# A change to a kernel

A Trainium2 kernel in raw Bass. Each change is traced through the code before it is run; then its result is given, and at the end why.

## The inputs

The reference program's inputs, by name, type and shape:

~~~text
L0_attn_x: float32 [8, 256, 128]
L0_attn_gamma: float32 [128]
L0_attn_beta: float32 [128]
L0_attn_w_qkv: float32 [384, 128]
L0_ffn_wq: float32 [128, 128]
L0_ffn_wk: float32 [32, 128]
L0_ffn_wv: float32 [32, 128]
L0_ffn_wo: float32 [128, 128]
L0_ffn_q_gain: float32 [16]
L0_ffn_k_gain: float32 [4]
L0_ffn_fc_s1: float32 [8, 128, 64]
L0_ffn_fc_s2: float32 [8, 512, 64]
L0_ffn_fc_mix: float32 [8, 512, 128]
L0_ffn_fc_logits: float32 [8]
L0_ffn_pj_s1: float32 [8, 512, 64]
L0_ffn_pj_s2: float32 [8, 128, 64]
L0_ffn_pj_mix: float32 [8, 128, 512]
L0_ffn_pj_logits: float32 [8]
~~~

## The kernel

This version passes the check below. Parts that the changes do not touch are left out, as marked.

~~~python
from contextlib import ExitStack
import concourse.bass as bass
from concourse import mybir
F32 = mybir.dt.float32
BF16 = mybir.dt.bfloat16
U32 = mybir.dt.uint32
ALU = mybir.AluOpType
ACT = mybir.ActivationFunctionType
AX_X = mybir.AxisListType.X
P = 128
BATCH, SEQ, E = 8, 256, 128
HEADS, KV_HEADS, D = 16, 4, 8
GROUPS, QUADS = 4, 4
STRIP = 32
STRIPS = SEQ // STRIP
STREAMS = 4
TURNS = BATCH // STREAMS
TILES = SEQ // P
NHT = TILES * (HEADS + KV_HEADS)
ROWS = 3 * STRIP
MROWS = ROWS + QUADS
HID, BLK, BANK, TOPK = 512, 64, 8, 2
NB_IN = {"fc": E // BLK, "pj": HID // BLK}
SCALE = float(D) ** -0.5
# ... lines 25 to 27 left out
for _name, _width in (("ident", P), ("perm", P), ("mask_s", STRIP), ("mask_st", STRIP), ("quad", QUADS),
                      ("ones_bd", STRIP), ("negsel", P), ("cos", TILES * D), ("sin", TILES * D), ("ones", BLK)):
# ... lines 30 to 38 left out
def prob_units():
    units = []
    for a, b in ((0, None), (1, 7), (2, 6), (3, 5)):
        for g in (0, 2):
            unit = [(a, g, 2, 0)]
            if b is not None:
                unit.append((b, g, 2, 2 * (SEQ - STRIP * a)))
            units.append(unit)
    units.append([(4, 0, 4, 0)])
    return units
S_UNITS, P_UNITS = score_units(), prob_units()
NS, NP = len(S_UNITS), len(P_UNITS)
# ... lines 51 to 57 stand in the diff
          (3, "dve", "low"), (4, "sp", "rows_low"), (7, "dve", "bd_q"), (8, "dve", "bd_k0"), (9, "dve", "bd_k1")]
CHAINS = {
    "front": [(0, "sp", "load"), (2, "dve", "ln_stats"), (2, "pool", "ln_root"), (3, "dve", "ln_out"), (3, "pe", "tr"),
              (4, "dve", "xt"), (4, "pe", "proj"), (5, "pe", "proj_v"), (6, "act", "vbd")]
             + [(5 + t, e, s) for t, e, s in _SPLIT],
    "middle": [(0, "pe", "perm"), (1, "dve", "residual"), (1, "dve", "ln_stats"), (1, "pool", "ln_root"), (2, "dve", "ln_out"),
               (2, "act", "squares"), (3, "dve", "rms_var"), (3, "pool", "rms_root"), (4, "dve", "rms_hat"), (4, "pe", "tr"),
               (5, "act", "xt"), (5, "pe", "proj_tok"), (6, "act", "tok_copy"), (6, "pe", "proj_v"), (7, "act", "vbd"),
               (7, "dve", "head_sums"), (7, "pool", "head_root"), (11, "dve", "head_norm"), (11, "pool", "rope_cos"),
               (12, "dve", "rope_sin"), (12, "pool", "rope_add"), (13, "pe", "tr_qk")]
              + [(14 + t, e, s) for t, e, s in _SPLIT],
    "end": [(0, "pe", "wo"), (1, "dve", "residual"), (1, "act", "squares"), (1, "pool", "sum2"), (2, "dve", "rms_var"),
            (2, "pool", "rms_root"), (3, "dve", "rms_hat"), (3, "pe", "tr"), (4, "act", "xt"), (4, "pe", "fc0"),
            (5, "act", "relu0"), (5, "pool", "square0"), (5, "pe", "fc1"), (6, "act", "relu1"), (6, "pool", "square1"),
            (7, "pe", "pj"), (8, "dve", "last_sum"), (8, "dve", "ln_stats"), (8, "pool", "ln_root"), (9, "dve", "ln_out"),
            (10, "sp", "store")],
    "fold": [(0, "pe", "s1_tr"), (1, "dve", "s1_copy")]
            + [(m + t, e, f"{s}{m}") for m in range(2 * TOPK) for t, e, s in ((1, "pe", "mix"), (2, "act", "copy_a"), (2, "dve", "copy_b"), (3, "sp", "roll"))]
            + [(7, "pe", "fold_fc"), (9, "pe", "fold_pj"), (10, "dve", "fold_copy")],
# ... lines 77 to 89 stand in the diff
            self.count[step, key] = taken[step]
            if step in FRONT_STEPS:
# ... lines 92 to 104 stand in the diff
    return SEQ - STRIP * s
def build(nc, io, out):
    with ExitStack() as ctx:
        def sb(name, shape, dt=F32):
            return ctx.enter_context(nc.sbuf_tensor(name, shape, dt))
        def psum(name, shape, dt=F32):
            return ctx.enter_context(nc.psum_tensor(name, shape, dt))
        def sem(name):
            return ctx.enter_context(nc.semaphore(name))
        front = psum("front", [P, 2, 512])
        score = psum("score", [P, S_RING, 512])
        score_t = psum("score_t", [P, T_RING, 512])
        pv_bank = psum("pv_bank", [P, 512])
# ... lines 118 to 123 left out
        ident_b = sb("ident_b", [P, P], BF16)
        mask_s = sb("mask_s", [P, STRIP], BF16)
        mask_st = sb("mask_st", [P, STRIP], BF16)
# ... lines 127 to 138 left out
        k_bd = [[sb(f"k_bd{q}_{n}", [MROWS, GROUPS * STRIPS, P], BF16) for n in range(2)] for q in range(STREAMS)]
        v_bd = [sb(f"v_bd{q}", [P, STRIPS, GROUPS, STRIP]) for q in range(STREAMS)]
        def per_stream(name, shape, dt=F32):
            return [sb(f"{name}{q}", shape, dt) for q in first_streams]
        def streams():
            return {
                "x_in": per_stream("x_in", [P, TILES, E]), "x_hat": per_stream("x_hat", [P, TILES, E]),
                "x1": per_stream("x1_", [P, TILES, E]), "y1": per_stream("y1_", [P, TILES, E]), "x2": per_stream("x2_", [P, TILES, E]),
                "x_t": per_stream("x_t", [P, SEQ]), "y_t": per_stream("y_t", [P, SEQ]),
                "q_rows": per_stream("q_rows", [MROWS, 2, GROUPS, SEQ], BF16),
                "k_rows": per_stream("k_rows", [ROWS, GROUPS, SEQ], BF16),
                "q_bd": per_stream("q_bd", [ROWS, GROUPS * STRIPS, P], BF16),
# ... lines 151 to 155 left out
        S = streams()
        parts = sb("parts", [P, 3, 2 * SEQ], BF16)
        qk_res = sb("qk_res", [P, 2 * SEQ])
        k_rows_p1 = sb("k_rows_p1", [ROWS, GROUPS, SEQ], BF16)
# ... lines 160 to 183 left out
        x_in, x_hat, x1, y1, x2, x_t, y_t = (S[n] for n in ("x_in", "x_hat", "x1", "y1", "x2", "x_t", "y_t"))
        q_rows, k_rows, q_bd = (S[n] for n in ("q_rows", "k_rows", "q_bd"))
# ... lines 186 to 193 left out
        mx = sb("mx", [P, GROUPS, STRIPS])
        mx_parts = sb("mx_parts", [P, 2, GROUPS * STRIPS], BF16)
        mx_t = sb("mx_t", [2 * GROUPS * STRIPS, P], BF16)
        probs = sb("probs", [P, P_RING, 512])
        rden = sb("rden", [P, SEQ])
# ... lines 199 to 214 left out
        loaded = [tsem(f"loaded{q}") for q in range(STREAMS)]
# ... lines 216 to 218 left out
        s_done, s_read, m_ready, m_in = (tsem(n) for n in ("s_done", "s_read", "m_ready", "m_in"))
        t_done, p_ready, pv_done, y_ready = (tsem(n) for n in ("t_done", "p_ready", "pv_done", "y_ready"))
        dve_order = tsem("dve_order")
        def flat(tile):
            return tile[:].rearrange("p t e -> p (t e)")
        def source(key):
            return "proj" if key[0] == "front" else "tr_qk"
        members = []
        def sync_setup(sp):
# ... lines 228 to 242 left out
            for w, kind in enumerate(("fc", "pj")):
                for k in range(TOPK):
                    idx = sp.value_load(top_i[0:1, w, k:k + 1], min_val=0, max_val=BANK - 1)
                    members.append(idx)
                    if kind == "fc":
# ... lines 248 to 259 left out
        def sync_setup_end(sp):
            sp.wait_ge(b16_ready, 1)
            for q in range(STREAMS):
                for n in range(2):
                    src = negsel[ROWS:MROWS, :].rearrange("p (o n) -> p o n", o=1).to_broadcast([QUADS, GROUPS * STRIPS, P])
                    sp.dma_start(k_bd[q][n][ROWS:MROWS, :, :], src).then_inc(neg_in, 16)
            sp.wait_ge(neg_in, 16 * 2 * STREAMS)
        def pool_setup(pool):
            nc.gpsimd.memset(minus_half[:], -0.5).then_inc(pool_set, 1)
            for q in range(STREAMS):
                nc.gpsimd.memset(v_bd[q][:], 0.0).then_inc(pool_set, 1)
            pool.wait_ge(pool_set, 1 + STREAMS)
        def scalar_setup(act):
            act.wait_ge(coef_done, 1)
            nc.scalar.activation(coef_tmp[:, 1, :], coef_tmp[:, 0, :], ACT.Exp).then_inc(exp_done, 1)
            act.wait_ge(pool_set, 1 + STREAMS)
        def vector_setup(dve):
            n_chain = [0]
            def link(ins):
                n_chain[0] += 1
                ins.then_inc(set_chain, 1)
                dve.wait_ge(set_chain, n_chain[0])
# ... lines 282 to 288 left out
            nc.vector.tensor_tensor(coef_tmp[:, 0, :], top_v[:, :, 1], top_v[:, :, 0], ALU.subtract).then_inc(coef_done, 1)
            dve.wait_ge(exp_done, 1)
            link(nc.vector.tensor_scalar(coef_tmp[:, 2, :], coef_tmp[:, 1, :], 1.0, None, ALU.add))
            link(nc.vector.reciprocal(coef[:, :, 0], coef_tmp[:, 2, :]))
            nc.vector.tensor_tensor(coef[:, :, 1], coef[:, :, 0], coef_tmp[:, 1, :], ALU.mult).then_inc(coef_done, 1)
            dve.wait_ge(cst_in, 16)
            nc.vector.tensor_copy(ident_b[:], const("ident"))
# ... lines 296 to 300 left out
            tr = front[:, 0, :].rearrange("p (s n) -> p s n", s=4)
# ... lines 302 to 308 left out
        def vector_fold(dve, step):
            if step == "s1_copy":
                dve.wait_ge(w_tr, 1)
                nc.vector.tensor_copy(wqk_t[:, 0:P], score[:, 0, 0:128])
                nc.vector.tensor_copy(wqk_t[:, P:P + 32], score[:, 0, 128:160])
                for g in range(GROUPS):
                    nc.vector.tensor_copy(wv_t[1][:].rearrange("p (j g c) -> p j g c", j=4, g=4)[:, :, g, :],
                                          score[:, 0, 160:192].rearrange("p (j c) -> p j c", j=4))
                nc.vector.tensor_copy(wo_t[:], score[:, 0, 256:384]).then_inc(w_ready, 1)
                dve.wait_ge(coefp_done, 1)
                nc.vector.tensor_copy(coef_b[:], score_t[0:BLK, 2, 0:4]).then_inc(coefb_done, 1)
                dve.wait_ge(s1_tr, 1)
                for k in range(TOPK):
                    nc.vector.tensor_copy(fc_s1_t[k][:], pv_bank[0:BLK, k * P:(k + 1) * P])
                    ins = nc.vector.tensor_copy(pj_s1_t[k][:], score_t[0:BLK, k, :])
                ins.then_inc(s1_ready, 1)
                dve.wait_ge(coefb_done, 1)
            elif step == "fold_copy":
                dve.wait_ge(folded, 2)
                nc.vector.tensor_copy(w_fc[:], score_t[:, 2, :])
                nc.vector.tensor_copy(w_pj[:].rearrange("p t n -> p (t n)"), pv_bank[:]).then_inc(fold_read, 1)
# ... lines 330 to 337 left out
                for at, h, src in ((0, HEADS, gain_in[:, 0:HEADS]), (TILES * HEADS, KV_HEADS, gain_in[:, HEADS:])):
                    ins = nc.vector.tensor_copy(gain[:, at:at + TILES * h].rearrange("p (t h) -> p t h", t=TILES),
                                                src.rearrange("p (o h) -> p o h", o=1).to_broadcast([P, TILES, h]))
                ins.then_inc(fold_read, 1)
                dve.wait_ge(fold_read, 2)
            else:
# ... lines 344 to 347 left out
                for rep in range(2):
                    ins = nc.vector.tensor_scalar(twice_at(m, 1, rep), mixed_at(m, 1), coef_b[:, m:m + 1], None, ALU.mult)
                ins.then_inc(read_b, 1)
        def scalar_fold(act, step):
# ... lines 352 to 356 left out
            for rep in range(2):
                ins = nc.scalar.activation(twice_at(m, 0, rep), mixed_at(m, 0), ACT.Copy, scale=coef_b[:, m:m + 1])
            ins.then_inc(read_a, 1)
# ... lines 360 to 367 left out
        def mix_bank(m, half):
            return (score if m % 2 == 0 else score_t)[0:BLK, half, :]
# ... lines 370 to 377 left out
        def tensor_setup(pe):
# ... lines 379 to 381 left out
            for s in range(3):
                mm = pe.transpose(front[:, 0, s * P:(s + 1) * P], w_raw[:, s, :], ident)
            mm.then_inc(wqkv_tr, 1)
            pe.wait_ge(coef_done, 2)
            pe.matmul(score_t[0:BLK, 2, 0:4], const("ones")[0:1, :], coef[:].rearrange("p a b -> p (a b)"),
                      start=True, stop=True).then_inc(coefp_done, 1)
            pe.wait_ge(w_in, 64)
            pe.transpose(score[:, 0, 0:128], w_raw[:, 3, :], ident)
            pe.transpose(score[:, 0, 128:192], wkv_raw[:], ident[0:64, 0:64])
            pe.wait_ge(wo_ready, 1)
            pe.transpose(score[:, 0, 256:384], wo_perm[:], ident).then_inc(w_tr, 1)
            pe.wait_ge(w_ready, 1)
        def tensor_fold(pe, step):
            ident = const("ident")
            if step == "s1_tr":
                pe.wait_ge(bank_in, 16 * 12)
                for k in range(TOPK):
                    pe.transpose(pv_bank[0:BLK, k * P:(k + 1) * P], fc_s1_sb[k][:], ident)
                    for t in range(4):
                        mm = pe.transpose(score_t[0:BLK, k, t * P:(t + 1) * P], pj_s1_sb[k][:, t, :], ident)
                mm.then_inc(s1_tr, 1)
            elif step == "fold_fc":
                pe.wait_ge(coefb_done, 1)
                for k in range(TOPK):
                    pe.wait_ge(roll_in[k], 16)
                    for g in range(2):
                        mm = pe.matmul(score_t[BLK * g:BLK * g + BLK, 2, :], fc_s1_t[k][:, BLK * g:BLK * g + BLK],
                                       rolled[k][:, g * 512:(g + 1) * 512], start=(k == 0), stop=(k == 1), skip_group_check=True)
                mm.then_inc(folded, 1)
            elif step == "fold_pj":
                for k in range(TOPK):
                    pe.wait_ge(roll_in[2 + k], 16)
                    for g in range(8):
                        t, h = divmod(g, 2)
                        mm = pe.matmul(pv_bank[BLK * h:BLK * h + BLK, t * P:(t + 1) * P],
# ... lines 417 to 419 left out
            else:
                m = int(step[-1])
                w, k = divmod(m, TOPK)
# ... lines 423 to 436 left out
                                               fc_s2_sb[k][rows, t, :], start=True, stop=True)
                        else:
                            mm = pe.matmul(mix_bank(m, half)[:, g * BLK:(g + 1) * BLK],
                                           pj_mix_sb[k][rows, :].rearrange("p (d g) -> p g d", g=8)[:, g, :],
                                           pj_s2_sb[k][rows, :], start=True, stop=True)
                mm.then_inc(mixed, 1)
        def sync_program(sp, plan, x_rows, o_rows):
            for tick in range(plan.ticks):
                for step, key in plan.at(tick, "sp"):
                    kind, q = key
                    n = plan.count[step, key]
# ... lines 448 to 456 stand in the diff
                        sp.dma_start(o_rows[q], x2[q][:]).then_inc(stored, 16)
                    else:
                        name, moves = {
                            "rows_high": ("high", ((q_rows, 0, 0, 0), (q_rows, 0, 1, 0), (k_rows, 0, 0, 0), (k_rows, 0, 2, 0))),
                            "rows_mid": ("mid", ((q_rows, 0, 2, 1), (k_rows, 0, 1, 1))),
                            "rows_low": ("low", ((k_rows, 1, 0, 0), (k_rows, 1, 1, 1), (k_rows, 1, 2, 2),
                                                 (q_rows, 1, 0, 2), (q_rows, 1, 1, 1), (q_rows, 1, 2, 0)))}[step]
                        sp.wait_ge(done[name], plan.count[name, key])
                        if step == "rows_low" and n > 1:
                            sp.wait_ge(done["bd_k1"], n - 1)
                        for rows, n_pass, block, part in moves:
                            signal = rows_p1 if n_pass else (rows_q0 if rows is q_rows else rows_k0)
                            at = SEQ if rows is q_rows else 0
                            if rows is q_rows:
                                dst = q_rows[q][:, n_pass]
# ... lines 472 to 484 stand in the diff
                for step, key in plan.at(tick, "pool"):
                    kind, q = key
                    if step == "ln_root":
                        pool.wait_ge(done["ln_stats"], plan.count["ln_stats", key])
                        nc.gpsimd.tensor_tensor(rstd_ln[q][:], var_ln[q][:], minus_half[:, 0:TILES], ALU.pow).then_inc(done[step], 1)
                    elif step == "rms_root":
                        pool.wait_ge(done["rms_var"], plan.count["rms_var", key])
                        nc.gpsimd.tensor_tensor(rstd_rms[q][:], var_rms[q][:], minus_half[:, 0:TILES], ALU.pow).then_inc(done[step], 1)
                    elif step == "head_root":
                        pool.wait_ge(done["head_sums"], plan.count["head_sums", key])
                        nc.gpsimd.tensor_tensor(head_rr[:], head_var[:], minus_half[:], ALU.pow).then_inc(done[step], 1)
                    elif step == "rope_cos":
                        pool.wait_ge(done["head_norm"], plan.count["head_norm", key])
                        nc.gpsimd.tensor_tensor(qk_c[:], qk_n[:], cos_t[:], ALU.mult).then_inc(done[step], 1)
                    elif step == "rope_add":
# ... lines 500 to 504 left out
                        keys = [t[:, SEQ:].rearrange("p (a o c) -> p a o c", o=1, c=D).to_broadcast([P, 2 * QUADS, GROUPS, D]) for t in (qk_c, qk_s)]
                        nc.gpsimd.tensor_tensor(rot[:, 0:SEQ].rearrange("p (a c g) -> p a g c", c=D, g=4), keys[0], keys[1], ALU.add).then_inc(done[step], 1)
# ... lines 507 to 510 left out
                    else:
# ... lines 512 to 514 left out
                        nc.gpsimd.tensor_tensor(hid_t[:, 2 * half:2 * half + 2, :].rearrange("p h n -> p (h n)"), relu[:], relu[:], ALU.mult).then_inc(done[step], 1)
        def scalar_program(act, plan):
            for tick in range(plan.ticks):
                for step, key in plan.at(tick, "act"):
                    kind, q = key
                    n = plan.count[step, key]
                    if kind == "fold":
                        scalar_fold(act, step)
                    elif step == "squares":
                        if kind == "middle":
# ... lines 525 to 534 left out
                    elif step == "xt":
                        bank, use = plan.use["tr", key]
                        act.wait_ge(front_full[bank], use)
                        nc.scalar.activation(x_t[q][:], front[:, bank, 0:SEQ], ACT.Copy).then_inc(front_read[bank], 1)
                    elif step == "tok_copy":
# ... lines 540 to 543 left out
                        nc.scalar.activation(qk_sq[:], front[:, bank, 0:NHT * D], ACT.Square)
                        nc.scalar.activation(qk_tok[:], front[:, bank, 0:NHT * D], ACT.Copy).then_inc(front_read[bank], 1)
                    elif step == "vbd":
                        bank, use = plan.use["proj_v", key]
                        act.wait_ge(front_full[bank], use)
                        for j in range(QUADS):
                            r = slice(STRIP * j, STRIP * j + STRIP)
                            ins = nc.scalar.activation(v_bd[q][r, :, :, D * j:D * j + D],
                                                       front[r, bank, 0:SEQ].rearrange("p (s g c) -> p s g c", g=4, c=D), ACT.Copy)
                        ins.then_inc(front_read[bank], 1)
                    elif step == "high":
# ... lines 555 to 560 left out
                        nc.scalar.activation(parts[:, 0, :], front[:, bank, :], ACT.Copy).then_inc(done[step], 1)
                    elif step == "mid":
                        bank, use = plan.use[source(key), key]
                        act.wait_ge(front_read[bank], use)
                        nc.scalar.activation(parts[:, 1, :], qk_res[:], ACT.Copy).then_inc(done[step], 1)
                    else:
                        half = int(step[-1])
                        bank, use = plan.use[f"fc{half}", key]
                        act.wait_ge(front_full[bank], use)
                        if half:
                            act.wait_ge(done["square0"], n)
# ... lines 572 to 585 stand in the diff
                n_order[0] += 1
                ins.then_inc(dve_order, 1)
                dve.wait_ge(dve_order, n_order[0])
            def step_of(step, key):
                kind, q = key
                if kind == "fold":
                    vector_fold(dve, step)
                elif step == "ln_stats":
                    if kind == "front":
                        dve.wait_ge(loaded[q], 16)
                        src = x_in[q]
                    else:
                        src = x1[q]
                    for t in range(TILES):
                        ins = nc.vector.bn_stats(bn[q][:, t, :], src[:, t, :])
                    link(ins)
                    for t in range(TILES):
                        ins = nc.vector.bn_aggr(mv[q][:, t, :], bn[q][:, t, :])
                    link(ins)
                    nc.vector.tensor_scalar(var_ln[q][:], mv[q][:, :, 1], LN_EPS, None, ALU.add).then_inc(done[step], 1)
                elif step == "ln_out":
                    src, dst = {"front": (x_in, x_hat), "middle": (x1, y1), "end": (x1, x2)}[kind]
                    dve.wait_ge(done["ln_root"], plan.count["ln_root", key])
                    for t in range(TILES):
                        ins = nc.vector.tensor_scalar(dst[q][:, t, :], src[q][:, t, :], mv[q][:, t, 0:1], rstd_ln[q][:, t:t + 1],
                                                      ALU.subtract, ALU.mult)
                    ins.then_inc(done[step], 1)
                elif step == "rms_var":
                    dve.wait_ge(done["squares"], TILES * plan.count["squares", key])
                    nc.vector.tensor_scalar(var_rms[q][:], sumsq[q][:], 1.0 / E, RMS_EPS, ALU.mult, ALU.add).then_inc(done[step], 1)
                elif step == "rms_hat":
                    dve.wait_ge(done["rms_root"], plan.count["rms_root", key])
                    src = y1[q] if kind == "middle" else x2[q]
                    for t in range(TILES):
                        ins = nc.vector.tensor_scalar(x_hat[q][:, t, :], src[:, t, :], rstd_rms[q][:, t:t + 1], None, ALU.mult)
                    ins.then_inc(done[step], 1)
                elif step == "xt":
                    bank, use = plan.use["tr", key]
                    dve.wait_ge(front_full[bank], use)
                    nc.vector.tensor_scalar(x_t[q][:], front[:, bank, 0:SEQ], gamma[:, 0:1], beta[:, 0:1], ALU.mult, ALU.add).then_inc(front_read[bank], 1)
                elif step == "residual":
                    bank, use = plan.use["perm" if kind == "middle" else "wo", key]
                    a, dst = (x_in, x1) if kind == "middle" else (y1, x2)
                    dve.wait_ge(front_full[bank], use)
                    nc.vector.tensor_tensor(flat(dst[q]), flat(a[q]), front[:, bank, 0:SEQ], ALU.add).then_inc(front_read[bank], 1)
                    dve.wait_ge(front_read[bank], use)
                elif step == "last_sum":
# ... lines 633 to 635 left out
                    nc.vector.tensor_tensor(flat(x1[q]), flat(x1[q]), front[:, bank, 0:SEQ], ALU.add).then_inc(front_read[bank], 1)
                    dve.wait_ge(front_read[bank], use)
                elif step == "head_sums":
                    bank, use = plan.use["proj_tok", key]
                    dve.wait_ge(front_read[bank], use)
                    link(nc.vector.tensor_reduce(head_ss[:], qk_sq[:].rearrange("p (a c) -> p a c", c=D), AX_X, ALU.add))
                    nc.vector.tensor_scalar(head_var[:], head_ss[:], 1.0 / D, RMS_EPS, ALU.mult, ALU.add).then_inc(done[step], 1)
                elif step == "head_norm":
                    dve.wait_ge(done["head_root"], plan.count["head_root", key])
                    link(nc.vector.tensor_tensor(head_rg[:], head_rr[:], gain[:], ALU.mult))
                    nc.vector.tensor_tensor(qk_n[:].rearrange("p (a c) -> p a c", c=D), qk_tok[:].rearrange("p (a c) -> p a c", c=D),
                                            head_rg[:].rearrange("p (a o) -> p a o", o=1).to_broadcast([P, NHT, D]), ALU.mult).then_inc(done[step], 1)
                    dve.wait_ge(done[step], plan.count[step, key])
                elif step == "rope_sin":
                    halves = [t[:].rearrange("p (a h c) -> p a h c", h=2, c=4) for t in (qk_s, qk_n, sin_t)]
                    for h in range(2):
                        ins = nc.vector.tensor_tensor(halves[0][:, :, h, :], halves[1][:, :, 1 - h, :], halves[2][:, :, h, :], ALU.mult)
                    ins.then_inc(done[step], 1)
                elif step == "resid":
                    bank, use = plan.use[source(key), key]
                    dve.wait_ge(done["high"], plan.count["high", key])
                    nc.vector.tensor_tensor(qk_res[:], front[:, bank, :], parts[:, 0, :], ALU.subtract).then_inc(front_read[bank], 1)
                elif step == "low":
                    dve.wait_ge(done["mid"], plan.count["mid", key])
                    nc.vector.tensor_tensor(parts[:, 2, :], qk_res[:], parts[:, 1, :], ALU.subtract).then_inc(done[step], 1)
                else:
                    signal, dmas, src, dst = {"bd_q": (rows_q0, 3, q_rows[q][0:ROWS, 0], q_bd[q]),
                                              "bd_k0": (rows_k0, 3, k_rows[q][:], k_bd[q][0]),
                                              "bd_k1": (rows_p1, 6, k_rows_p1[:], k_bd[q][1])}[step]
                    dve.wait_ge(signal, 16 * dmas * plan.count[step, key])
                    for j in range(QUADS):
                        ins = nc.vector.tensor_scalar(dst[0:ROWS, :, STRIP * j:STRIP * j + STRIP],
                                                      src.rearrange("p g (s n) -> p (g s) n", n=STRIP),
                                                      const("quad")[0:ROWS, j:j + 1], None, ALU.mult)
                    ins.then_inc(done[step], 1)
# ... lines 671 to 708 stand in the diff
                    pe.wait_ge(s_read, use - S_RING + 1)
                bank = score[:, use % S_RING, :]
                first = True
                for strip, g0, ng, off in S_UNITS[u]:
                    w = keys_of(strip)
                    for g in range(g0, g0 + ng):
                        at = off + (g - g0) * w
                        pe.matmul(bank[:, at:at + w], q_bd[q][:, g * STRIPS + strip, :], k_rows[q][:, g, 0:w],
                                  start=first, stop=False, skip_group_check=True)
                        first = False
                    dst = bank[:, off:off + ng * w].rearrange("p (g k) -> p g k", g=ng)[:, :, w - STRIP:w]
                    mm = pe.matmul(dst, ident_b[:], mask_s[:].rearrange("p (o k) -> p o k", o=1).to_broadcast([P, ng, STRIP]),
                                   start=False, stop=True, skip_group_check=True)
                mm.then_inc(s_done, 1)
# ... lines 723 to 729 stand in the diff
                    pe.wait_ge(p_ready, n - T_RING + 1)
                bank = score_t[:, n % T_RING, :]
                first = True
                for strip, g0, ng, off in P_UNITS[u]:
                    w = queries_of(strip)
                    for g in range(g0, g0 + ng):
                        at = off + (g - g0) * w
                        for n_pass in range(2):
                            pe.matmul(bank[:, at:at + w], k_bd[q][n_pass][:, g * STRIPS + strip, :], q_rows[q][:, n_pass, g, STRIP * strip:],
                                      start=first, stop=False, skip_group_check=True)
                            first = False
                    dst = bank[:, off:off + ng * w].rearrange("p (g k) -> p g k", g=ng)[:, :, 0:STRIP]
                    mm = pe.matmul(dst, ident_b[:], mask_st[:].rearrange("p (o k) -> p o k", o=1).to_broadcast([P, ng, STRIP]),
                                   start=False, stop=True, skip_group_check=True)
                mm.then_inc(t_done, 1)
            def product(core, pr):
                q = core % STREAMS
                units = [2 * pr, 2 * pr + 1] if pr < 4 else [8]
                pe.wait_ge(p_ready, core * NP + units[-1] + 1)
                if pr == 0:
                    if core:
                        pe.wait_ge(y_ready, core)
                    if made_by(core):
                        bank, use = plan.use["proj_v", made_by(core)]
                        pe.wait_ge(front_read[bank], use)
                for r in range(len(P_UNITS[units[0]])):
                    for kind in range(2):
                        for g in range(GROUPS):
                            u = units[g // 2] if pr < 4 else 8
                            strip, g0, ng, off = P_UNITS[u][r]
                            w = queries_of(strip)
                            at = off + (g - g0) * w
                            lhs = v_bd[q][:, strip, g, :] if kind == 0 else const("ones_bd")
                            mm = pe.matmul(pv_bank[32 * g:32 * g + 32, kind * SEQ + STRIP * strip:(kind + 1) * SEQ], lhs,
                                           probs[:, (core * NP + u) % P_RING, at:at + w],
                                           start=(strip == 0 and kind == 0), stop=(pr == 4), skip_group_check=True)
                mm.then_inc(pv_done, 1)
            def step_of(step, key):
                kind, q = key
                bank, use = plan.use[step, key]
                dst = front[:, bank, :]
                if step == "perm":
                    pe.wait_ge(y_ready, q + 1)
                elif step == "wo":
                    pe.wait_ge(y_ready, STREAMS + q + 1)
                elif step == "tr":
                    stage = "ln_out" if kind == "front" else "rms_hat"
# ... lines 777 to 786 left out
                layer = 0 if kind == "front" else 1
                if step in ("perm", "tr", "wo", "pj", "proj_tok"):
                    for t in range(TILES):
                        cols = slice(t * P, (t + 1) * P)
                        if step == "perm":
                            mm = pe.transpose(dst[:, cols], y_t[q][:, cols], const("perm"))
                        elif step == "tr":
                            mm = pe.transpose(dst[:, cols], x_hat[q][:, t, :], ident)
                        elif step == "wo":
                            mm = pe.matmul(dst[:, cols], y_t[q][:, cols], wo_t[:], start=(t == 0), stop=True, skip_group_check=True)
# ... lines 797 to 805 left out
                elif step == "tr_qk":
                    for t in range(2 * TILES):
                        mm = pe.transpose(dst[:, t * P:(t + 1) * P], rot[:, t * P:(t + 1) * P], ident)
                elif step == "proj_v":
                    for s in range(STRIPS):
                        for j in range(QUADS):
                            mm = pe.matmul(dst[32 * j:32 * j + 32, s * 32:s * 32 + 32], x_t[q][:, STRIP * s:STRIP * s + STRIP],
                                           wv_t[layer][:, 32 * j:32 * j + 32], start=True, stop=True, skip_group_check=True)
                else:
                    for i in range(2):
                        h = 2 * int(step[-1]) + i
# ... lines 817 to 838 stand in the diff
                    else:
                        step_of(step, key)
        def clear_turn():
            with nc.Block() as block:
                @block.gpsimd
                def _(pool):
                    for s in turn_sems:
                        pool.sem_clear(s)
        x_flat = io["x"].rearrange("b n e -> (b n) e")
        o_flat = out.rearrange("b n e -> (b n) e")
        def rows_at(ap, at):
            return ap[bass.ds(at, SEQ)].rearrange("(t p) e -> p t e", p=P)
        with nc.Block() as block:
            @block.sync
            def _(sp):
                sync_setup(sp)
                sync_program(sp, PROLOGUE, None, None)
                sync_setup_end(sp)
            @block.gpsimd
            def _(pool):
                pool_setup(pool)
                pool_program(pool, PROLOGUE)
            @block.scalar
            def _(act):
                scalar_setup(act)
                scalar_program(act, PROLOGUE)
            @block.vector
            def _(dve):
                vector_setup(dve)
                vector_program(dve, PROLOGUE)
            @block.tensor
            def _(pe):
                tensor_setup(pe)
                tensor_program(pe, PROLOGUE)
        clear_turn()
        with nc.Fori(0, TURNS) as turn:
            here = turn * (STREAMS * SEQ)
            after = (turn * (STREAMS * SEQ) + STREAMS * SEQ) % (BATCH * SEQ)
            x_rows = [rows_at(x_flat, (after if q < 2 else here) + q * SEQ) for q in range(STREAMS)]
            o_rows = [rows_at(o_flat, here + q * SEQ) for q in range(STREAMS)]
            with nc.Block() as block:
                @block.sync
                def _(sp):
                    sync_program(sp, LOOP, x_rows, o_rows)
                @block.gpsimd
                def _(pool):
                    pool_program(pool, LOOP)
                @block.scalar
                def _(act):
                    scalar_program(act, LOOP)
                @block.vector
                def _(dve):
                    vector_program(dve, LOOP)
                @block.tensor
                def _(pe):
                    tensor_program(pe, LOOP)
# ... lines 895 to 900 left out
def _constants():
# ... lines 902 to 909 left out
    col = np.arange(STRIP)
    part("mask_s")[:] = np.where(col[None, :] > (rows % STRIP)[:, None], -3e38, 0.0)
    part("mask_st")[:] = np.where((rows % STRIP)[:, None] > col[None, :], -3e38, 0.0)
    part("quad")[:] = (rows // D % QUADS)[:, None] == np.arange(QUADS)[None, :]
    part("ones_bd")[:] = (rows // STRIP)[:, None] == (col // D)[None, :]
    part("negsel")[ROWS:MROWS] = -((rows // STRIP)[None, :] == np.arange(QUADS)[:, None]).astype(np.float32)
# ... lines 916 to 923 left out
def kernel(**inputs):
# ... lines 925 to 930 left out
    for name, given in _INS.items():
        a = _np.ascontiguousarray(inputs[given])
        arrays[f"in_{name}"] = a
        io[name] = nc.dram_tensor(f"in_{name}", a.shape, _mybir.dt.from_np(a.dtype), kind="ExternalInput").ap()
    arrays["in_consts"] = _constants()
    io["consts"] = nc.dram_tensor("in_consts", (P, CONST_COLS), _mybir.dt.float32, kind="ExternalInput").ap()
    out = nc.dram_tensor("out_x", (BATCH, SEQ, E), _mybir.dt.float32, kind="ExternalOutput").ap()
# ... lines 938 to 940 left out
~~~

## The check

Each version is built for the chip and then run in the instruction-level simulator with its race detector on. The run must end, and the outputs must be finite and agree with the reference within bounds. A version can fail by a data race, a semaphore race, a deadlock, NaN or inf, wrong values, a read of memory that it has not written, or a refusal by the build. The simulator fills memory that was never written with NaN and refuses most reads of bytes that still belong to an earlier tile.

## Change 1, to the kernel above

~~~diff
--- before.py
+++ after.py
@@ -51,7 +51,6 @@
 S_RING, T_RING, P_RING = 2, 3, 4
 BLOCK_TICKS = 14
 CORES = 2 * STREAMS
-MAX_TICK = NS
 T_START = 3
 S_USES = NS + 1
 _SPLIT = [(0, "act", "high"), (1, "dve", "resid"), (1, "sp", "rows_high"), (2, "act", "mid"), (3, "sp", "rows_mid"),
@@ -77,13 +76,12 @@
 }
 FRONT_STEPS = ("perm", "tr", "proj", "proj_v", "proj_tok", "tr_qk", "wo", "fc0", "fc1", "pj")
 class Schedule:
-    def __init__(self, chains, cores):
-        self.cores = cores
-        self.keys = [(kind, q) for _, kind, q in chains]
+    def __init__(self, chains, maxima, products):
+        self.maxima, self.products = maxima, products
         steps = [(start + t, n, i, engine, step, (kind, q)) for n, (start, kind, q) in enumerate(chains)
                  for i, (t, engine, step) in enumerate(CHAINS[kind])]
         self.steps = sorted(steps, key=lambda s: s[:3])
-        self.ticks = self.steps[-1][0] + 1
+        self.ticks = max([self.steps[-1][0] + 1] + [start + NS + 2 for start, _ in maxima])
         self.count, self.use, taken, used = {}, {}, {}, [0, 0]
         for _, _, _, _, step, key in self.steps:
             taken[step] = taken.get(step, 0) + 1
@@ -92,13 +90,19 @@
                 bank = sum(used) % 2
                 used[bank] += 1
                 self.use[step, key] = (bank, used[bank])
+    def maxima_at(self, tick):
+        return [(i, core, tick - start) for i, (start, core) in enumerate(self.maxima) if 0 <= tick - start <= NS + 1]
+    def products_at(self, tick):
+        return [(i, core, tick - start) for i, (start, core) in enumerate(self.products) if 0 <= tick - start <= NP]
     def at(self, tick, engine):
         return [(step, key) for t, _, _, e, step, key in self.steps if t == tick and e == engine]
-PROLOGUE = Schedule([(0, "front", 0), (6, "front", 1), (8, "fold", 0)], 0)
-LOOP = Schedule([(0, "front", 2), (BLOCK_TICKS, "front", 3)]
-                + [((q + 2) * BLOCK_TICKS, "middle", q) for q in range(STREAMS)]
-                + [((q + 6) * BLOCK_TICKS, "end", q) for q in range(STREAMS)]
-                + [(7 * BLOCK_TICKS + 6, "front", 0), (8 * BLOCK_TICKS + 6, "front", 1)], CORES)
+PROLOGUE = Schedule([(0, "front", 0), (6, "front", 1), (8, "fold", 0)], [(18, CORES)], [])
+LOOP = Schedule([(0, "front", 2), (BLOCK_TICKS - 2, "front", 3)]
+                + [((q + 1) * BLOCK_TICKS, "middle", q) for q in range(STREAMS)]
+                + [((q + 5) * BLOCK_TICKS, "end", q) for q in range(STREAMS)]
+                + [(5 * BLOCK_TICKS + 6, "front", 0), (6 * BLOCK_TICKS + 6, "front", 1)],
+                [(n * BLOCK_TICKS, n + 1) for n in range(CORES)],
+                [(n * BLOCK_TICKS + (T_START if n else 0), n) for n in range(CORES)])
 def keys_of(s):
     return STRIP * (s + 1)
 def queries_of(s):
@@ -448,9 +452,9 @@
                     if kind == "fold":
                         sync_fold(sp, step)
                     elif step == "load":
-                        if plan.cores and q < 2:
+                        if plan.products and q < 2:
                             sp.wait_ge(y_ready, STREAMS + q + 1)
-                        if plan.cores:
+                        if plan.products:
                             sp.dma_start(x_in[q][:], x_rows[q]).then_inc(loaded[q], 16)
                     elif step == "store":
                         sp.wait_ge(done["ln_out"], plan.count["ln_out", key])
@@ -472,13 +476,14 @@
                             else:
                                 dst = k_rows_p1[:] if n_pass else k_rows[q][:]
                             sp.dma_start(dst[32 * block:32 * block + 32], parts[:, part, at:at + SEQ]).then_inc(signal, 16)
-                core, k = divmod(tick, BLOCK_TICKS)
-                if core < plan.cores and k == MAX_TICK + 1:
-                    sp.wait_ge(s_read, (core + 1) * S_USES)
-                    for j in range(QUADS):
-                        sp.dma_start(q_rows[core % STREAMS][ROWS + j:ROWS + j + 1].rearrange("p a g (s n) -> p (a g s) n", n=STRIP),
-                                     mx_t[:, STRIP * j:STRIP * j + STRIP]).then_inc(m_in, 16)
-            if plan.cores:
+                for i, core, u in plan.maxima_at(tick):
+                    if u == NS + 1:
+                        sp.wait_ge(s_read, (i + 1) * S_USES)
+                        for j in range(QUADS):
+                            sp.dma_start(q_rows[core % STREAMS][ROWS + j:ROWS + j + 1].rearrange("p a g (s n) -> p (a g s) n", n=STRIP),
+                                         mx_t[:, STRIP * j:STRIP * j + STRIP]).then_inc(m_in, 16)
+            sp.wait_ge(m_in, 64 * len(plan.maxima))
+            if plan.products:
                 sp.wait_ge(stored, 16 * STREAMS)
         def pool_program(pool, plan):
             for tick in range(plan.ticks):
@@ -572,14 +577,14 @@
                         elif n > 1:
                             act.wait_ge(done["square1"], n - 1)
                         nc.scalar.activation(relu[:], front[:, bank, :], ACT.Relu).then_inc(front_read[bank], 1)
-                core, u = tick // BLOCK_TICKS - 1, tick % BLOCK_TICKS - T_START
-                if 0 <= core < plan.cores and 0 <= u < NP:
-                    n = core * NP + u
-                    act.wait_ge(t_done, n + 1)
-                    if n >= P_RING:
-                        c, v = divmod(n - P_RING, NP)
-                        act.wait_ge(pv_done, c * 5 + v // 2 + 1)
-                    nc.scalar.activation(probs[:, n % P_RING, :], score_t[:, n % T_RING, :], ACT.Exp, scale=SCALE).then_inc(p_ready, 1)
+                for i, core, u in plan.products_at(tick):
+                    if u < NP:
+                        n = i * NP + u
+                        act.wait_ge(t_done, n + 1)
+                        if n >= P_RING:
+                            c, v = divmod(n - P_RING, NP)
+                            act.wait_ge(pv_done, c * 5 + v // 2 + 1)
+                        nc.scalar.activation(probs[:, n % P_RING, :], score_t[:, n % T_RING, :], ACT.Exp, scale=SCALE).then_inc(p_ready, 1)
         def vector_program(dve, plan):
             n_order = [0]
             def link(ins):
@@ -671,38 +676,39 @@
             for tick in range(plan.ticks):
                 for step, key in plan.at(tick, "dve"):
                     step_of(step, key)
-                core, k = divmod(tick, BLOCK_TICKS)
-                if core < plan.cores and k < NS:
-                    use = core * S_USES + k
-                    dve.wait_ge(s_done, use + 1)
-                    for strip, g0, ng, off in S_UNITS[k]:
-                        w = keys_of(strip)
-                        ins = nc.vector.tensor_reduce(mx[:, g0:g0 + ng, strip],
-                                                      score[:, use % S_RING, off:off + ng * w].rearrange("p (g k) -> p g k", g=ng),
-                                                      AX_X, ALU.max)
-                    ins.then_inc(s_read, 1)
-                if core < plan.cores and k == MAX_TICK:
-                    dve.wait_ge(s_read, core * S_USES + NS)
-                    all_mx = mx[:].rearrange("p g s -> p (g s)")
-                    link(nc.vector.tensor_copy(mx_parts[:, 0, :], all_mx))
-                    nc.vector.tensor_tensor(mx_parts[:, 1, :], all_mx, mx_parts[:, 0, :], ALU.subtract).then_inc(m_ready, 1)
-                if core < plan.cores and k == MAX_TICK + 1:
-                    use = core * S_USES + NS
-                    dve.wait_ge(s_done, use + 1)
-                    if core:
-                        dve.wait_ge(m_in, 64 * core)
-                    nc.vector.tensor_copy(mx_t[:], score[0:64, use % S_RING, 0:64].bitcast(BF16)).then_inc(s_read, 1)
-                if 1 <= core <= plan.cores and k == MAX_TICK + 1:
-                    dve.wait_ge(pv_done, core * 5)
-                    link(nc.vector.reciprocal(rden[:], pv_bank[:, SEQ:]))
-                    nc.vector.tensor_tensor(y_t[(core - 1) % STREAMS][:], pv_bank[:, 0:SEQ], rden[:], ALU.mult).then_inc(y_ready, 1)
+                for i, core, u in plan.maxima_at(tick):
+                    use = i * S_USES + min(u, NS)
+                    if u < NS:
+                        dve.wait_ge(s_done, use + 1)
+                        for strip, g0, ng, off in S_UNITS[u]:
+                            w = keys_of(strip)
+                            ins = nc.vector.tensor_reduce(mx[:, g0:g0 + ng, strip],
+                                                          score[:, use % S_RING, off:off + ng * w].rearrange("p (g k) -> p g k", g=ng),
+                                                          AX_X, ALU.max)
+                        ins.then_inc(s_read, 1)
+                    elif u == NS:
+                        dve.wait_ge(s_read, use)
+                        all_mx = mx[:].rearrange("p g s -> p (g s)")
+                        link(nc.vector.tensor_copy(mx_parts[:, 0, :], all_mx))
+                        nc.vector.tensor_tensor(mx_parts[:, 1, :], all_mx, mx_parts[:, 0, :], ALU.subtract).then_inc(m_ready, 1)
+                    else:
+                        dve.wait_ge(s_done, use + 1)
+                        if i:
+                            dve.wait_ge(m_in, 64 * i)
+                        nc.vector.tensor_copy(mx_t[:], score[0:64, use % S_RING, 0:64].bitcast(BF16)).then_inc(s_read, 1)
+                for i, core, u in plan.products_at(tick):
+                    if u == NP:
+                        dve.wait_ge(pv_done, (i + 1) * 5)
+                        link(nc.vector.reciprocal(rden[:], pv_bank[:, SEQ:]))
+                        nc.vector.tensor_tensor(y_t[core % STREAMS][:], pv_bank[:, 0:SEQ], rden[:], ALU.mult).then_inc(y_ready, 1)
         def tensor_program(pe, plan):
             ident = const("ident")
             def made_by(core):
-                layer, q = divmod(core, STREAMS)
-                return ("middle", q) if layer else (("front", q) if q >= 2 else None)
-            def scores(core, u):
-                q, use = core % STREAMS, core * S_USES + u
+                if core < 2:
+                    return None
+                return ("middle" if STREAMS <= core < CORES else "front", core % STREAMS)
+            def scores(i, core, u):
+                q, use = core % STREAMS, i * S_USES + u
                 if u == 0 and made_by(core):
                     pe.wait_ge(done["bd_k0"], plan.count["bd_k0", made_by(core)])
                 if use >= S_RING:
@@ -723,7 +729,8 @@
             def scores_t(core, u):
                 q, n = core % STREAMS, core * NP + u
                 if u == 0:
-                    pe.wait_ge(m_in, 64 * (core + 1))
+                    if core:
+                        pe.wait_ge(m_in, 64 * core)
                     if made_by(core):
                         pe.wait_ge(done["bd_k1"], plan.count["bd_k1", made_by(core)])
                 if n >= T_RING:
@@ -817,22 +824,21 @@
                         mm = pe.matmul(dst[:, i * SEQ:(i + 1) * SEQ], w_fc[:, h * P:(h + 1) * P], x_t[q][:], start=(i == 0), stop=True, skip_group_check=True)
                 mm.then_inc(front_full[bank], 1)
             for tick in range(plan.ticks):
-                core, k = divmod(tick, BLOCK_TICKS)
-                if core < plan.cores and k < NS:
-                    scores(core, k)
-                if core < plan.cores and k == MAX_TICK + 1:
-                    pe.wait_ge(m_ready, core + 1)
-                    use = core * S_USES + NS
-                    pe.wait_ge(s_read, use - S_RING + 1)
-                    pe.transpose(score[0:64, use % S_RING, 0:64].bitcast(BF16), mx_parts[:].rearrange("p t n -> p (t n)"), ident_b[:]).then_inc(s_done, 1)
-                u = k - T_START
-                if 1 <= core <= plan.cores:
-                    if 0 <= u < NP:
-                        scores_t(core - 1, u)
-                    if u >= 2 and u % 2 == 0 and u < NP + 1:
-                        product(core - 1, u // 2 - 1)
+                for i, core, u in plan.maxima_at(tick):
+                    if u < NS:
+                        scores(i, core, u)
+                    elif u == NS + 1:
+                        pe.wait_ge(m_ready, i + 1)
+                        use = i * S_USES + NS
+                        pe.wait_ge(s_read, use - S_RING + 1)
+                        pe.transpose(score[0:64, use % S_RING, 0:64].bitcast(BF16), mx_parts[:].rearrange("p t n -> p (t n)"), ident_b[:]).then_inc(s_done, 1)
+                for _, core, u in plan.products_at(tick):
+                    if u < NP:
+                        scores_t(core, u)
+                    if u >= 2 and u % 2 == 0:
+                        product(core, u // 2 - 1)
                     if u == NP:
-                        product(core - 1, 4)
+                        product(core, 4)
                 for step, key in plan.at(tick, "pe"):
                     if key[0] == "fold":
                         tensor_fold(pe, step)
~~~

### Trace

**Step 1. The diff in order.**
- `MAX_TICK` goes. `T_START = 3` and `S_USES = NS + 1` stay.
- `Schedule` takes lists `maxima` and `products`, with `maxima_at` and `products_at`. `ticks` becomes a max.
- PROLOGUE gains maxima of core 8 at tick 18. LOOP moves every chain: front 3 to 12, middle q to 14(q+1), end q to 14(q+5), front 0 to 76, front 1 to 90.
- Sync: the load conditions are renamed. The wait before the `mx_t` to `q_rows` DMA is indexed by `i`. A wait on `m_in` is added at the end.
- Scalar: the Exp loop follows `products_at` (`score_t`, `probs`, `t_done`, `pv_done`, `p_ready`).
- Vector: maxima (`mx`, `mx_parts`, `mx_t`, `s_read`, `m_ready`) and the final division into `y_t` follow the two lists.
- Tensor: `made_by` is rewritten, `scores` takes `i`, `scores_t` waits `m_in` 64·core, and the dispatch loops change.

**Step 2. Semaphore counts of the maxima.** In LOOP, entry i holds core i+1, for i = 0..7. Does `scores_t` wait for the right row DMAs? Core 1 waits `m_in` 64, which is entry 0 (core 1). Core 4 waits 256, entry 3 (core 4). Core 7 waits 448, entry 6 (core 7). Core 0 waits for nothing in this block: its rows come from the prologue or from entry 7 of the previous turn. The added `sp.wait_ge(m_in, 64 * len(plan.maxima))` gives 64 in the prologue and 512 in the loop, so those rows have landed before the block ends. The DMA semaphore reaches its full count, which is what the Trainium skill's page "DMA: Bandwidth & Descriptors" asks for before data counts as landed. This closes.

**Step 3. `s_read` and `s_done`.** Each entry has NS units of reductions and one copy to `mx_t`, so S_USES uses. `use = i * S_USES + min(u, NS)` gives NS both at u = NS and at u = NS+1. At u = NS the wait is `s_read >= use`, the NS units of this entry. At NS+1 it waits `use + 1` on `s_done`. The `mx_t` copy waits `m_in` 64·i before overwriting. Sync waits `(i + 1) * S_USES`. Counts agree for i = 0, 3 and 7.

**Step 4. Prologue entry for core 8.** `made_by(8)` gives ("front", 0), since 8 is not below CORES. Its `bd_k0` count exists in PROLOGUE. Does the fold still hold `score` banks 0 and 1 at tick 18? The mix steps of m = 0 and 2 use them at ticks 9 and 11, with copies at 10 and 12. On PE `fold_pj` at tick 17 waits `roll_in[2 + k]`, which follows the rolls of m = 2 and 3. The sync fold lines linking a roll to `read_a` and `read_b` are left out, so that link is not checked. Ticks: max(last step + 1, 18+NS+2), so the entry completes.

**Step 5. Products.** Core 0 runs from tick 0. Core n runs from 14n+3, so n = 1 from 17, n = 4 from 59, n = 7 from 101. NP = 4·2+1 = 9, so the division is at start+9: core 0 at 9, core 1 at 26, core 4 at 68, core 7 at 110. PE at u = 2, 4, 6, 8 issues pairs 0..3, and at u = 9 pair 4. `products_at` gives u at most NP, so the dropped bound `u < NP + 1` excludes nothing. Entry numbers equal core numbers, so `core * NP + u` matches `i * NP + u`.

**Step 6. Chains against products.** Middle 0 at 14 needs `y_ready` 1 (tick 9). Middle 1 at 28 needs 2 (tick 26). End 0 at 70 needs 5 (tick 68). End 3 at 112 needs 8 (tick 110). Middle 0 has `bd_k0` at 14+14+8 = 36, and core 4's maxima start at 42. Front 2 has `bd_k0` at 13, core 2's maxima at 14. Front 0 of the next turn has `bd_k0` at 76+13 = 89, core 8's maxima at 98. No wait precedes its producer here.

**Step 7. Shared split buffers.** `parts`, `qk_res` and `k_rows_p1` serve splits at 5, 17, 28, 42, 56, 70, 81 and 95. The split of middle 3 ends with `bd_k1` at 79; front 0's `high` is at 81. The smallest gap is 11 ticks against a span of 10, so these do not interleave.

**Step 8. Per-stream buffers of stream 0: end 0 against front 0.** These chains were at 84 and 104, twenty ticks apart. Now they are at 70 and 76. Do they overlap in a buffer of the same q? End 0 reads `x_t[0]` for fc0 and fc1 at 74 and 75, front 0 writes it at 80. `x_hat[0]` is last read at 73, then written at 79. `x_in[0]` is loaded after `y_ready` 5, after the middle residual. Those are apart.

The layer-norm statistics are not. End has (8, "dve", "ln_stats"), (8, "pool", "ln_root") and (9, "dve", "ln_out"): ticks 78, 78, 79. Front has (2, "dve", "ln_stats"), (2, "pool", "ln_root") and (3, "dve", "ln_out"): ticks 78, 78, 79. The sort by (tick, n, i) puts end first. The DVE queue is then:
- tick 78: end 0 `last_sum`; end 0 `ln_stats` writes `bn[0]`, `mv[0]`, `var_ln[0]`;
- tick 78: front 0 `ln_stats` writes `bn[0]`, `mv[0]`, `var_ln[0]` again;
- tick 79: end 0 `ln_out` reads `mv[q][:, t, 0:1]` and `rstd_ln[q]`; front 0 `ln_out`.

**Step 9. Does any wait separate them?** Front's `ln_stats` waits only `loaded[q] >= 16`, then its own `dve_order` links. The Pool's end `ln_root` reads `var_ln[0]` after `done["ln_stats"]` reaches end's count. Nothing makes the second DVE write of `var_ln[0]` wait for `done["ln_root"]`. That is an unordered write against a Pool read. Likewise Pool's front `ln_root` rewrites `rstd_ln[0]` after waiting only on front's `ln_stats`, while DVE's end `ln_out` reads it after waiting only on end's `ln_root` count: unordered again. The architecture page of the Trainium skill states that engines run in parallel and synchronise only through semaphores, so tick numbers order nothing between Pool and DVE.

**Step 10. Values.** `mv[0]` holds front's means when end 0 normalises `x1[0]`, in DVE program order. So the stored x2 of stream 0 takes the mean of the next turn's input: finite and wrong. Stream 1 repeats it: end 1 at 84 and front 1 at 90 both reach `ln_stats` at 92. Streams 2 and 3 have fronts at 0 and 12 and are free of it. Buffer declarations for these names are left out, but both chains index the same q.

**Step 11. Weighing.** The ring counts and the new waits hold. The overlap of end q and front q for q = 0 and 1 gives unordered pairs on `var_ln` and `rstd_ln` on every schedule, met in the first turn before the wrong output can be compared. The forecast is a reported data race, with wrong values behind it.

Verdict before the run: it fails with a data race (chance of passing: 4 in 100).

### Result

The version failed with a data race.

~~~text
RaceCondition: Single-core race (core 0)
WRITE(var_ln0) without proper synchronization with prior op READ(var_ln0) which is Pool instruction #43, but this WRITE is only synchronized with Pool instructions through #42.
Prior Instruction I-1122 :  PL TensorTensor wait:S[ln_stats_done]>=7 out=[dt.float32@rstd_ln0_set:[[2, 128], [1, 2]]] in=[dt.float32@var_ln0_set:[[2, 128], [1, 2]], dt.float32@minus_half_set:[[40, 128], [1, 2]]] op=AluOpType.pow  update:S[ln_root_done]++1
Current Instruction I-2021 : DVE TensorScalarPtr wait:S[dve_order]>=34 out=[dt.float32@var_ln0_set:[[2, 128], [1, 2]]] in=[dt.float32@mv0_set+1:[[4, 128], [2, 2]], 0.00001] op0=AluOpType.add reverse0=False op1=AluOpType.bypass reverse1=False apply_transpose=False is_tensor_scalar_addr=False is_scalar_tensor_tensor=False is_tensor_tensor_scan=False negate_second_output=False  update:S[ln_stats_done]++1
~~~

## Trying a fix

Step 9 found this: Pool instruction #43 is end 0's `ln_root` reading `var_ln0`, and I-2021 is front 0's `ln_stats` at the same tick, 78. Stream 1 repeats it at 92. Front q must reach `ln_stats` after end q's `ln_out`, so both chain starts move.

~~~diff
--- before.py
+++ after.py
@@ -101,5 +101,5 @@
                 + [((q + 1) * BLOCK_TICKS, "middle", q) for q in range(STREAMS)]
                 + [((q + 5) * BLOCK_TICKS, "end", q) for q in range(STREAMS)]
-                + [(5 * BLOCK_TICKS + 6, "front", 0), (6 * BLOCK_TICKS + 6, "front", 1)],
+                + [(5 * BLOCK_TICKS + 8, "front", 0), (6 * BLOCK_TICKS + 8, "front", 1)],
                 [(n * BLOCK_TICKS, n + 1) for n in range(CORES)],
                 [(n * BLOCK_TICKS + (T_START if n else 0), n) for n in range(CORES)])
~~~

Front `ln_stats` moves to 80 and 94, after end's `ln_out` at 79 and 93, whose `ln_root` wait covers the Pool read. Front 0's `bd_k0` falls at 91, before core 8's maxima at 98; the splits start at 83 and 97, clear of 79 and 92. The risk is the front bank order: `wo` at 84 needs `resid` at 84, which waits only on `high`. Left-out waits and a second hidden race remain possible. Chance of passing: 85 in 100.

The patched version passed the check.

The pass confirms that front starts at 78 and 92 remove the reported pair of stream 0 and leave no such pair reported for stream 1; the patched version was not run on a chip. It cures the fault by schedule order, without a new wait, and gives up two ticks of overlap. The forecast's claim that `wo` needs `resid` rests likely on a bank wait in left-out lines. The printed `resid` waits only on `high`, as stated.

## Why change 1 failed

The deciding rule comes from the code and the Trainium skill's architecture page: engines run in parallel and only semaphores order them. Before the change, end 0's `ln_out` at tick 93, with its wait on `ln_root`, came ahead of front 0's `ln_stats` at 106. A chip would be harmed too: the unordered pair is real there, and by DVE queue order end 0's `ln_out` would read front 0's `mv[0]`, giving wrong values (not run).

The trace in hindsight. The forecast of the trace was right. Step 8 decided it by putting both `ln_stats` on one tick, and step 9 by finding no wait on `ln_root` before the second write.

One remark of step 1 is false: LOOP does not move every chain, since `(0, "front", 2)` stands at tick 0 both before and after the change. Nothing later rests on it, as step 10 places front 2 at 0.

Step 9's second pair, on `rstd_ln[0]`, and step 10's overwritten `mv[0]` follow from the same order but were not reported. The patched version has neither: front 0's statistics at 80 follow end 0's `ln_out` at 79, and stream 1 has 94 against 93. Its pass agrees with the counts of steps 2, 3, 5 and 6 in the simulator. Step 4 left the roll waits open, as their lines are left out. Step 10 rested on buffers whose declarations are left out; the message confirms that both chains use one `var_ln0`, while it names `mv0` only in front 0's instruction.

To carry over. When a change moves chains in a static schedule closer together, list for each per-stream buffer the tick of its last use in one chain and of its first write in the next, small statistics buffers included. Then check that, where the last use is on another engine, a wait that covers it is ordered before that write.
